# A change to a kernel

A Trainium2 kernel in raw Bass. Each change is traced through the code before it is run; then its result is given, and at the end why.

## The inputs

From the reference program:

~~~python
kernel_name = 'mk_decoder_postln_d2_seqx_r4_266c80'
~~~

The reference program's inputs, by name, type and shape:

~~~text
x: float32 [16, 128, 256]
ctx_1024: float32 [16, 128, 256]
L0_attn_q: float32 [256]
L0_attn_k: float32 [256]
L0_attn_log_decay: float32 [16]
L0_attn_norm_weight: float32 [256]
L0_attn_o_w: float32 [256, 256]
L0_xattn_Wq: float32 [256, 256]
L0_xattn_bq: float32 [256]
L0_xattn_Wk: float32 [256, 256]
L0_xattn_bk: float32 [256]
L0_xattn_Wv: float32 [256, 256]
L0_xattn_bv: float32 [256]
L0_xattn_Wo: float32 [256, 256]
L0_xattn_bo: float32 [256]
L0_ffn_w_gate: float32 [704, 256]
L0_ffn_w_up: float32 [704, 256]
L0_ffn_w_down: float32 [256, 704]
L1_attn_gamma1: float32 [256]
L1_attn_beta1: float32 [256]
L1_attn_wq: float32 [256, 16, 16]
L1_attn_wk: float32 [256, 16, 16]
L1_attn_wv: float32 [256, 16, 16]
L1_attn_wo: float32 [16, 16, 256]
L1_attn_w1: float32 [256, 1024]
L1_attn_b1: float32 [1024]
L1_attn_w2: float32 [1024, 256]
L1_attn_b2: float32 [256]
L1_xattn_Wq: float32 [256, 256]
L1_xattn_bq: float32 [256]
L1_xattn_Wk: float32 [256, 256]
L1_xattn_bk: float32 [256]
L1_xattn_Wv: float32 [256, 256]
L1_xattn_bv: float32 [256]
L1_xattn_Wo: float32 [256, 256]
L1_xattn_bo: float32 [256]
L1_ffn_gate_w: float32 [256, 8]
L1_ffn_gate_b: float32 [8]
L1_ffn_w1: float32 [8, 256, 512]
L1_ffn_b1: float32 [8, 512]
L1_ffn_w2: float32 [8, 512, 256]
L1_ffn_b2: float32 [8, 256]
~~~

## The kernel

This version passes the check below. Parts that the changes do not touch are left out, as marked.

~~~python
from contextlib import ExitStack
import numpy as np
import concourse.bass as bass
from concourse import mybir
ALU = mybir.AluOpType
ACT = mybir.ActivationFunctionType
AX = mybir.AxisListType
F32 = mybir.dt.float32
U32 = mybir.dt.uint32
P = 128
B = 16
D = 256
H = 16
DH = D // H
NS = 4
HC = P // DH
F0 = 704
F0C = 6
FH = F0 // 2
F1 = 1024
F1C = F1 // P
E = 8
EH = 512
EHC = EH // P
UP = 2 * EH + EHC
EW_N = UP + EHC * D
VP = 384
LC = 272
STAB = 0.001
NLN = 7
NQ = 3
BIG = float(2 ** 22)
ROUND = float(2 ** 23)
BELOW = 1.0 - 2.0 ** -23
HR = 32
NR = P // HR
NC = H // NR
VO = 24
BATCHES = [range(0, 8), range(8, 16)]
REGION = [len(b) * P for b in BATCHES]
TILES = [2 * len(b) + E - 1 for b in BATCHES]
NTMAX = max(TILES)
NEW = 2
ZROWS = 2048
HOP = 0.1
START_BANK = 7
WCOLS = [("oT", 2 * D), ("q0", 2 * D), ("kv0", 4 * D), ("o0", 2 * D),
         ("q1", 2 * D), ("kv1", 4 * D), ("wo1", 2 * D), ("w1", 2 * F1), ("w2", F1C * D),
         ("q2", 2 * D), ("kv2", 4 * D), ("o2", 2 * D), ("gate", 2 * E)]
ROWS = [("bkv0", 2 * D), ("bq0", D), ("bo0", D), ("b2", D), ("bkv2", 2 * D), ("bq2", D), ("bo2", D),
        ("gb", E)]
COLS = [("q", 2), ("k", 2), ("ld", 2), ("nw", 2), ("gamma", 2), ("beta", 2), ("b1", F1C)]
CONST = [("cos", DH), ("sin", DH), ("ident", P), ("block", P), ("mask8", HC), ("iota", E), ("kkeep", 1),
         ("kminus", 1), ("before", P), ("region0", E), ("region1", E), ("tiles", NTMAX)]
def spans(table):
    at, out = 0, {}
    for name, n in table:
        out[name] = (at, at + n)
        at += n
    return out, at
class Fill:
    def __init__(self, at, prior, full, out, also=0):
        self.at, self.prior, self.full, self.out, self.also = at, prior, full, out, also
class Banks:
    def __init__(self):
        self.full, self.out = [0] * 8, [0] * 8
        self.open = [(b, 0) for b in range(8)]
    def use(self, at, n, tiled):
        prior = {}
        for b in range(at, at + n):
            home, value = self.open[b]
            prior[home] = max(value, prior.get(home, 0))
        self.full[at] += 1
        if tiled:
            self.full[at + 1] += 1
        self.out[at] += 1
        for b in range(at, at + n):
            self.open[b] = (at, self.out[at])
        return Fill(at, prior, self.full[at], self.out[at], self.full[at + 1] if tiled else 0)
class Program:
    def __init__(self, e, own):
        self.e, self.own, self.n, self.passed = e, own, 0, {}
    def wait_ge(self, sem, value):
        if value > self.passed.get(sem.name, 0):
            self.passed[sem.name] = value
            self.e.wait_ge(sem, value)
    def step(self, ins):
        self.n += 1
        ins.then_inc(self.own, 1)
        return self.n
    def after(self, n):
        self.wait_ge(self.own, n)
def piece(pe=0.0, fills=(), work=(), needs=(), alone=False):
    return pe, fills, work, needs, alone
def plan_attention(n, a, rope):
    K, V, Q = (n, "xT", a), (n, "kv", a), (n, "q", a)
    load = a and n + NS < B
    yield piece(2.1, [K, V], [("d", 0.76, V), ("A", 0.38, K), *[("s", 0.5, None)] * load])
    yield piece(0.95, [Q], [("p", 0.72, (n, "bo", a)), ("D", 0.42, Q)])
# ... lines 100 to 113 left out
def plan_sample(n):
    y, gu, w1 = (n, "y"), [(n, "gu", j) for j in range(2)], [(n, "w1", j) for j in range(2)]
    yield piece(work=[("D", 0.72, None), ("A", 0.7, None)], needs=[(n, "x")], alone=n < NS)
    yield piece(1.31, [y], [("D", 0.15, None), ("p", 0.57, (n, "root")), ("A", 0.37, y)])
    yield piece(work=[("D", 1.34, None), ("P", 0.57, None)], needs=[(n, "root")])
# ... lines 119 to 138 left out
    yield piece(work=[("p", 0.72, (n, "twice")), ("D", 0.41, None)])
    load = n + NS < B
    yield piece(0.25, [(n, "nT", 1)], [*[("s", 0.5, None), ("l", 3.2, (n + NS, "x"))] * load, ("A", 0.8, (n, "nT", 1))])
    yield piece(1.79, w1[:1], [("A", 1.14, w1[0])])
    yield piece(1.79, w1[1:], [("A", 1.14, w1[1])], [(n, "nT", 1)], True)
# ... lines 144 to 147 left out
def plan_slot(s):
    for n in range(s, B, NS):
        yield from plan_sample(n)
def plan_weights():
    for i in range(9):
        yield piece(work=[("D", 2.25, None), ("A", 0.63, ("abs", i))], needs=[("w4", i // 4), *[("wq", i - 2)] * (i > 1)],
                    alone=True)
        yield piece(work=[("D", 1.4, None), ("P", 1.2, ("wq", i)) if i % 2 else ("D", 0.7, ("wq", i))],
                    needs=[("abs", i)])
    for i in range(2):
        for c in range(2):
            f = [("W", "wgu", i, c, j) for j in range(2)]
            yield piece(0.9, f, [("A", 0.42, f[0]), ("A", 0.42, "wgu" if i and c else f[1])],
                        [("wq", j) for j in range(4 + 4 * i)])
    for i in range(0, F0C, 2):
        f = [("W", "wdn", i + j) for j in range(2)]
        yield piece(0.82, f, [("A", 0.37, f[0]), ("A", 0.37, f[1])], [("wq", 8)])
    yield piece(work=[("S", 0.5, "wdn")])
def plan_router():
    for b, samples in enumerate(BATCHES):
        for n in samples:
            yield piece(0.25, [(n, "x6T")], [("A", 0.36, (n, "x6T"))], [(n, "done", 1)])
            yield piece(0.37, [(n, "lg")], [("D", 0.2, (n, "lg")), ("D", 0.4, None), ("A", 0.21, None)])
            yield piece(work=[("D", 1.9, None)])
            yield piece(0.4, [(n, "rank")], [("D", 0.78, (n, "rank")), ("P", 2.32, None), ("L", 2.6, (n, "sent"))])
        yield piece(work=[("D", 4.0, ("table", b))])
TILE_OF = [(b, j) for b in range(len(BATCHES)) for j in range(TILES[b])]
FIRST = [sum(TILES[:b]) for b in range(len(BATCHES))]
# ... lines 176 to 202 left out
def plan_moe():
    batch = {n: b for b, samples in enumerate(BATCHES) for n in samples}
    for what, x in moe_turns():
        xT, h, y = (("M", k, x) for k in ("xT", "h", "y"))
        if what in ("rows", "load up", "load down"):
            b = TILE_OF[x][0]
            before = {"rows": ("f", "M", "xT", x - 2), "load up": ("M", "h", x - 2), "load down": ("f", "M", "y", x - 2)}
            yield piece(work=[("S", 0.6 if what == "load down" else 1.1, None),
                              ("L", {"rows": 3.2, "load up": 4.6, "load down": 5.0}[what], (what, x))], alone=True,
                        needs=[("table", b), *[(n, "sent") for n in BATCHES[b]], *[before[what]] * (x > 1)])
        elif what == "turn":
            yield piece(0.3, [xT], [("D", 0.43, xT)], [("rows", x)], True)
        elif what == "up":
            yield piece(1.85, [h], [("A", 1.48, h)], [xT, ("load up", x)], True)
        elif what == "down":
            yield piece(1.78, [y], [("D", 0.43, y)], [h, ("load down", x), *[("stored", x - 2)] * (x > 1)], True)
        elif what == "store":
            yield piece(work=[("S", 0.5, None), ("L", 5.0, ("stored", x))], needs=[y], alone=True)
        elif what == "gates":
            yield piece(0.13, [(x, "gT")], [("A", 0.33, (x, "gT"))], [("table", batch[x])], True)
        elif what == "bias":
            yield piece(0.5, [(x, "b2")], [("D", 0.43, (x, "b2"))], [(x, "gT"), *((n, "sent") for n in BATCHES[batch[x]])],
                        True)
        elif what == "fetch":
            b = batch[x]
            end = FIRST[b] + TILES[b]
            first = x == 0 or b == len(BATCHES) - 1
            yield piece(work=[("P", 2.1, None), ("L", 2.6, (x, "fetched"))], alone=True,
                        needs=[("stored", end - 1), ("stored", end - 2), *[(x - 1, "joined")] * (not first)])
        elif what == "join":
            yield piece(work=[("D", 1.75, (x, "joined")), ("P", 0.57, (x, "root2"))], needs=[(x, "fetched"), (x, "b2")],
                        alone=True)
        else:
            yield piece(work=[("D", 0.41, None), ("S", 0.5, None)], needs=[(x, "root2")], alone=True)
class Work:
    def __init__(self, part, at, engine, before, needs, fills=()):
        self.part, self.at, self.engine, self.before, self.needs = part, at, engine, before, needs
        self.fills, self.steps, self.end = fills, [], None
def works_of(part, pieces):
    chain, out = None, []
    for at, (pe, fills, work, needs, alone) in enumerate(pieces):
        chain, new = None if alone else chain, True
        for engine, us, name in [("PE", pe, None)] * (pe > 0) + list(work):
            if not (out and out[-1].at == at and out[-1].engine == engine):
                out.append(Work(part, at, engine.upper(), chain, list(needs) if new or alone else [],
                                fills if engine == "PE" else ()))
            out[-1].steps.append((us, name))
            if engine.isupper():
                chain, new = out[-1], False
    return out
PAIRS = {"score": True, "prob": True, "gu": False, "hqT": False}
def orders_of(parts, there):
    queues = []
    for p, pieces in enumerate(parts):
        queues.append({})
        for x in works_of(p, pieces):
            queues[p].setdefault(x.engine, []).append(x)
    banks, fills, where, empty, free = Banks(), {}, {}, [0.0] * 8, {}
    empty[START_BANK], start = 5.0, banks.use(START_BANK, 1, False)
    order = {engine: [] for engine in ("PE", "D", "A", "P", "S")}
    done = {engine: [0] * len(parts) for engine in order}
    never = 1e9
    def places(names, now):
        left, at, out = list(empty), now, []
        for name in names:
            if name[1] in PAIRS:
                b = min(range(7), key=lambda b: (max(left[b:b + 2]), b % 2))
                n = 2
            else:
                at = max(at, min(left) + HOP)
                b = min((b for b in range(8) if left[b] + HOP <= at), key=lambda b: (left[b ^ 1] + HOP <= at, -left[b]),
                        default=0)
                n = 1
            at = max(at, max(left[b:b + n]) + HOP)
            left[b:b + n] = [never] * n
            out.append((b, n))
        return at, out
    while True:
        best = None
        for p, q in enumerate(queues):
            for engine, line in q.items():
                x = line[0]
                if x.before is not None and x.before.end is None or any(name not in there for name in x.needs):
                    continue
                ready = max([0.0] + [there[name] + HOP for name in x.needs])
                if x.before is not None:
                    ready = max(ready, x.before.end + (2 * HOP if x.before.engine == "PE" else HOP))
                at, spots = ready if engine == "L" else max(ready, free.get(engine, 0.0)), []
                if x.fills:
                    at, spots = places(x.fills, at)
                rank = (round(at, 3), p == len(parts) - 1, ready)
                if at < never and (best is None or rank < best[0]):
                    best = rank, x, at, spots
        if best is None:
            break
        rank, x, at, spots = best
        for name, (b, n) in zip(x.fills, spots):
            empty[b:b + n], where[name] = [never] * n, (b, n)
            fills.setdefault(name[0], {})[name[1] if len(name) == 2 else name[1:]] = banks.use(b, n, n > 1 and PAIRS[name[1]])
        for us, name in x.steps:
            at += us
            if name is not None:
                there[name] = at
            if name in where:
                b, n = where[name]
                empty[b:b + n] = [at] * n
        for name in x.fills:
            there["f", *name] = at + HOP
        x.end = at
        if x.engine != "L":
            free[x.engine] = at
            order[x.engine] += [x.part] * (x.at + 1 - done[x.engine][x.part])
            done[x.engine][x.part] = x.at + 1
        q = queues[x.part]
        q[x.engine].pop(0)
        if not q[x.engine]:
            del q[x.engine]
    return order, fills, start
def decoder_kernel(nc, xg, xTg, cTg, wts, w4gu, w4dn, rows, cols, const, moe_w, moe_b2, zeros, out):
    W, nW = spans(WCOLS)
    R, nR = spans(ROWS)
    C, nC = spans(COLS)
    T, nT = spans(CONST)
    there = {(s, "x"): 4.5 + 4.0 * s for s in range(NS)} | {("w4", i): 16.0 + 3.0 * i for i in range(3)}
    order, fills, start_fill = orders_of([*(plan_slot(s) for s in range(NS)), plan_weights(), plan_router(), plan_moe()],
                                         there)
    U, M, WU = fills, fills["M"], fills["W"]
    with ExitStack() as ctx:
        def sb(name, *shape, dtype=F32):
            return ctx.enter_context(nc.sbuf_tensor(name, [P, *shape], dtype))
        def sem(name):
            return ctx.enter_context(nc.semaphore(name))
        def sems(name, n=NS):
            return [sem(f"{name}{i}") for i in range(n)]
        wall = sb("wall", nW)
        w = lambda name: wall[:, W[name][0]:W[name][1]]
        wgu = sb("wgu", 2, 2 * F0)
        wdn = sb("wdn", F0C, D)
        row = sb("row", nR)
        col = sb("col", nC)
        cst = sb("cst", nT)
        r = lambda name: row[:, R[name][0]:R[name][1]]
        c_ = lambda name: col[:, C[name][0]:C[name][1]]
        k_ = lambda name: cst[:, T[name][0]:T[name][1]]
        ident = k_("ident")
        mask8 = k_("mask8")
        ones = sb("ones", P)
        mhalf = sb("mhalf", 1)
        lam = sb("lam", 2)
        par = sb("par", 8)
        XA, XB, Z, Y, AT = (sb(name, NS, D) for name in ("XA", "XB", "Z", "Y", "AT"))
        XT = sb("XT", NS, 2, P)
        cT = sb("cT", NS, 2, P)
        VS = sb("VS", NS, VP)
        PT = [sb(f"PT{s}", 2048) for s in range(NS)]
        KB = [sb(f"KB{s}", 1024) for s in range(NS)]
        stat = sb("stat", NS, 9)
        sm = sb("sm", NS, 2, 3, 24)
        X6 = sb("X6", B, D)
        x6T = sb("x6T", 2, P)
        b2m = sb("b2m", D)
        gT = sb("gT", P)
        EW = [sb(f"EW{i}", EW_N) for i in range(NEW)]
        XS = [sb(f"XS{i}", D) for i in range(2)]
        XST = [sb(f"XST{i}", 2, P) for i in range(2)]
        HM = [sb(f"HM{i}", EHC, P) for i in range(2)]
        YB = [sb(f"YB{i}", D) for i in range(2)]
        G = [sb(f"G{i}", D) for i in range(2)]
        mv2 = sb("mv2", B, 9)
        lg = sb("lg", E)
        pr = sb("pr", E)
        gm = sb("gm", 2)
        mx8 = sb("mx8", B, 8)
        ix8 = sb("ix8", 8, dtype=U32)
        ixf = sb("ixf", 2)
        sel = sb("sel", B, 2, E)
        mask = sb("mask", E)
        gates = sb("gates", B, E)
        pos = sb("pos", 2, E)
        posf = sb("posf", B, 2)
        idx = sb("idx", B, 2, dtype=U32)
        back_idx = sb("back_idx", B, 2, dtype=U32)
        base = sb("base", len(BATCHES), E)
        cnt = sb("cnt", 3, E)
        below = sb("below", NTMAX, E)
        tcol = sb("tcol", 3, NTMAX)
        tab = [sb(f"tab{b}", 2, TILES[b], dtype=U32) for b in range(len(BATCHES))]
        ps = ctx.enter_context(nc.psum_tensor("ps", [P, 8, 512], F32))
        xs_d = [nc.dram_tensor(f"xs_d{b}", (E * REGION[b] + TILES[b] * P, D), F32, kind="Internal").ap()
                for b in range(len(BATCHES))]
        ys_d = [nc.dram_tensor(f"ys_d{b}", (TILES[b] * P, D), F32, kind="Internal").ap()
                for b in range(len(BATCHES))]
        filled, emptied = sems("filled", 8), sems("emptied", 8)
        ld_col, ld_cst, ld_row, ld_dn, ld_b2 = (sem("ld_" + n) for n in ("col", "cst", "row", "dn", "b2"))
        ld_w, ld_gu, ld_xT, ld_x, ld_c = sems("ld_w", 3), sems("ld_gu", 2), sems("ld_xT"), sems("ld_x"), sems("ld_c")
        ld_up, ld_down, ld_xs = sems("ld_up", NEW), sems("ld_down", NEW), sems("ld_xs", 2)
        stored, zeroed = sem("stored"), sem("zeroed")
        memsets, lam_exp, par_qk, oT_ready, lam_ready = (sem(n) for n in (
            "memsets", "lam_exp", "par_qk", "oT_ready", "lam_ready"))
        (scanned, squared, ss_ready, rs_ready, var_ready, root_ready, normed, turned, roped, with_bo, xn_ready,
         abs_ready, xq_ready, silu_ready, hy_ready, hq_ready, k1_ready, twice_ready,
         gelu_ready) = (sems(n) for n in (
             "scanned", "squared", "ss_ready", "rs_ready", "var_ready", "root_ready", "normed", "turned", "roped",
             "with_bo", "xn_ready", "abs_ready", "xq_ready", "silu_ready", "hy_ready", "hq_ready", "k1_ready", "twice_ready", "gelu_ready"))
        wxn_ready, wabs_ready, wy_ready, wq_even, wq_odd = (sem(n) for n in (
            "wxn_ready", "wabs_ready", "wy_ready", "wq_even", "wq_odd"))
        lg_ready, pr_ready, mask_ready, idx_ready, tab_ready, back_ready, var6, root6, out_ready = (sem(n) for n in (
            "lg_ready", "pr_ready", "mask_ready", "idx_ready", "tab_ready", "back_ready", "var6", "root6", "out_ready"))
        scattered, ys_stored = sems("scattered", len(BATCHES)), sems("ys_stored", 2)
        gathered, joined = sems("gathered", 2), sems("joined", 2)
        gathered_last = sems("gathered_last", len(BATCHES[-1]) // 2)
        vector_step = sem("vector_step")
        def v3(ap, n):
            return ap.rearrange("p (a b) -> p a b", b=n)
        def bc(ap, *shape):
            return ap.to_broadcast([ap.shape[0], *shape])
        def slot(n):
            return n % NS
        def turn(n):
            return n // NS
        def norm_count(n, k):
            return turn(n) * NLN + k + 1
        def half(s, j):
            return PT[s][:, j * 1024:(j + 1) * 1024]
        def rowsK(s):
            return PT[s][:, 0:NC * P]
        def rowsQ(s):
            return PT[s][:, NC * P:2 * NC * P]
        def padded(ap):
            return ap.rearrange("p (h d) -> p h d", d=HR)
        def KT(s):
            return KB[s][:, 0:NC * P]
        def QT(s):
            return KB[s][:, NC * P:2 * NC * P]
        def xT_in(s):
            return v3(Y[:, s, :], P)
        def qpT(s):
            return v3(KB[s][:, 0:2 * P], P)
        def V1(s):
            return v3(PT[s][:, 0:2 * (P + 1)], P + 1)
        def S1(s):
            return v3(PT[s][:, LC:2 * LC], LC // 2)
        kw = [min(P, F0 - k * P) for k in range(F0C)]
        spare = X6[:, :, :].rearrange("p a b -> p (a b)")
        raw = [(EW[0][:, 0:F0C * D], F0C * D), (EW[1][:, 0:F0C * D], F0C * D), (spare[:, 0:2 * F0], 2 * F0)]
        wq_tmp = [spare[:, 1408 + 1024 * i:1408 + 1024 * (i + 1)] for i in range(2)]
        ws = spare[:, 3456:3456 + 192].rearrange("p (a b c) -> p a b c", a=2, b=3)
        wq_parts = [(i, lo, min(512, n - lo)) for i, (_, n) in enumerate(raw) for lo in range(0, n, 512)]
        gu_ready = WU["wgu", 1, 1, 1]
        dn_ready = WU["wdn", F0C - 1]
        batch_of = {n: b for b, samples in enumerate(BATCHES) for n in samples}
        def rows_back(b, n, i):
            if b < len(BATCHES) - 1:
                return G[i][:, :]
            j = 2 * (n - BATCHES[b][0]) + i
            return EW[j // 8][:, j % 8 * D:(j % 8 + 1) * D]
        def claim(k, u):
            for b, n in u.prior.items():
                k.wait_ge(emptied[b], n)
        def mm(k, o, pairs):
            for i, (a, b) in enumerate(pairs):
                last = k.e.matmul(o, a, b, start=(i == 0), stop=(i == len(pairs) - 1))
            return last
        def pe_transpose(k, u, src, n=2):
            for c in range(n):
                last = k.e.transpose(ps[:, u.at, c * P:(c + 1) * P], src[:, c * P:(c + 1) * P], ident)
            last.then_inc(filled[u.at], 1)
        def pe_scores(k, pair, lhsT, rhs, rows_):
            for c in range(NC):
                for n in range(NR):
                    lane, at = slice(n * HR, n * HR + rows_), pair[n // 2].at + n % 2
                    last = k.e.matmul(ps[:, at, c * P:(c + 1) * P], lhsT[lane, c * P:(c + 1) * P],
                                      rhs[lane, c * P:(c + 1) * P], start=True, stop=True)
                    if c == NC - 1:
                        last.then_inc(filled[at], 1)
        def pe_attention(k, n, a, X, rope):
# ... lines 479 to 499 left out
            for name, made, src in (("kT", "kv", rowsK(s)), ("qT", "q", rowsQ(s))):
# ... lines 501 to 504 left out
                else:
                    k.wait_ge(emptied[x.at], x.out)
                k.wait_ge(memsets, 4 + NS)
                pe_transpose(k, u, src, NC)
            yield
# ... lines 510 to 551 left out
        def pe_turn_affine(k, n, j, ln):
            s, u = slot(n), U[n]["nT", j]
            claim(k, u)
            k.wait_ge(normed[s], norm_count(n, ln))
            pe_transpose(k, u, Y[:, s, :])
# ... lines 557 to 674 left out
        def pe_weights(k):
# ... lines 676 to 678 left out
            for i in range(2):
                rows6 = v3(raw[i][0], D)
                for c in range(2):
                    for j in range(2):
# ... lines 683 to 690 left out
                    yield
            rows2 = v3(raw[2][0], F0)
            for m in range(F0C):
                u = WU["wdn", m]
# ... lines 695 to 765 left out
        def pe_start(k):
            u = start_fill
            k.wait_ge(par_qk, 1)
            k.wait_ge(ld_cst, 16)
            k.e.matmul(ps[:, u.at, 0:2], k_("block"), par[:, 0:2], start=True, stop=True).then_inc(filled[u.at], 1)
        def dve_stats(k, v, src, var):
            e = k.e
            k.after(k.step(e.bn_stats(v[:, 0:6], src)))
            k.after(k.step(e.bn_aggr(v[:, 6:8], v[:, 0:6])))
            return e.tensor_scalar(v[:, 8:9], v[:, 7:8], var, None, ALU.add)
        def dve_norm_stats(k, s, src, eps=1e-5):
            dve_stats(k, stat[:, s, :], src, eps).then_inc(var_ready[s], 1)
        def dve_norm(k, n, ln, src, dst):
            s = slot(n)
            v = stat[:, s, :]
            k.wait_ge(root_ready[s], norm_count(n, ln))
            k.e.tensor_scalar(dst, src, v[:, 6:7], v[:, 7:8], ALU.subtract, ALU.mult).then_inc(normed[s], 1)
        def dve_fp4_head(k, src, n, tmp, small, xn_sem):
            e, m = k.e, n // DH
            am, sc, ri = (small(j)[:, 0:m] for j in range(3))
            k.after(k.step(e.tensor_reduce(am, v3(src, DH), AX.X, ALU.max, apply_absolute_value=True)))
            k.after(k.step(e.tensor_scalar(sc, am, -1.0 / 6.0, -1e-12, ALU.mult, ALU.min)))
            k.after(k.step(e.reciprocal(ri, sc)))
            k.after(k.step(e.tensor_scalar(ri, ri, -BELOW, None, ALU.mult)))
            e.tensor_tensor(v3(tmp[:, 0:n], DH), v3(src, DH), bc(ri.unsqueeze(2), m, DH), ALU.mult).then_inc(xn_sem, 1)
        def dve_fp4_tail(k, n, tmp):
            e, xn, y = k.e, tmp[:, 0:n], tmp[:, 512:512 + n]
            k.after(k.step(e.scalar_tensor_tensor(out=xn, in0=y, scalar=1.5 * BIG, in1=xn, op0=ALU.max, op1=ALU.add)))
            return e.scalar_tensor_tensor(out=y, in0=y, scalar=1.5 * BIG, in1=xn, op0=ALU.max, op1=ALU.subtract)
        def dve_fp4_scale(k, dst, n, tmp, small):
            m = n // DH
            return k.e.tensor_tensor(v3(dst, DH), v3(tmp[:, 512:512 + n], DH),
                                     bc(small(1)[:, 0:m].unsqueeze(2), m, DH), ALU.mult)
        def dve_attention(k, n, a, X, rope, xout):
            e, s, u_ = k.e, slot(n), U[n]
            bkv, bq = r("bkv" + "02"[a]), r("bq" + "02"[a])
            u = u_["kv", a]
            k.wait_ge(ld_row, 16)
            k.wait_ge(memsets, 4 + NS)
            k.wait_ge(filled[u.at], u.full)
            dst = v3(AT[:, s, :], DH) if rope else padded(rowsK(s))[:, :, 0:DH]
# ... lines 807 to 959 left out
        def dve_weights(k):
            for i, (f, lo, width) in enumerate(wq_parts):
                part, tmp, small = raw[f][0][:, lo:lo + width], wq_tmp[i % 2], lambda j: ws[:, i % 2, j, :]
                k.wait_ge((*ld_gu, ld_dn)[f], 16)
                if i >= 2:
                    k.wait_ge(wq_odd if i % 2 else wq_even, i // 2)
# ... lines 966 to 1103 left out
        def act_copy(k, u, dst):
            k.wait_ge(filled[u.at], u.full)
            k.e.copy(dst, v3(ps[:, u.at, 0:D], P)).then_inc(emptied[u.at], 1)
        def act_abs(k, n, tmp, xn_sem, abs_sem, count):
            k.wait_ge(xn_sem, count)
            k.e.activation(tmp[:, 512:512 + n], tmp[:, 0:n], ACT.Abs, scale=BIG).then_inc(abs_sem, 1)
# ... lines 1110 to 1144 left out
        def act_turn_affine(k, n, j):
            s, u = slot(n), U[n]["nT", j]
            k.wait_ge(filled[u.at], u.full)
            for c in range(2):
                ins = k.e.activation(XT[:, s, c, :], ps[:, u.at, c * P:(c + 1) * P], ACT.Identity,
                                     scale=c_("gamma")[:, c:c + 1], bias=c_("beta")[:, c:c + 1])
            ins.then_inc(emptied[u.at], 1)
# ... lines 1152 to 1165 left out
            yield from act_attention(k, n, 0, True)
            act_abs(k, D, half(s, 0), xn_ready[s], abs_ready[s], turn(n) * NQ + 1)
            yield
            yield
            act_copy(k, u_["xqT"], XT[:, s, :, :])
            yield
            for j in range(2):
                u = u_["gu", j]
                k.wait_ge(filled[u.at], u.full)
                e.activation(KB[s][:, j * FH:(j + 1) * FH], ps[:, u.at, 0:FH], ACT.Silu).then_inc(silu_ready[s], 1)
                yield
            act_abs(k, FH, half(s, 0), xn_ready[s], abs_ready[s], turn(n) * NQ + 2)
            yield
            yield
            act_abs(k, FH, half(s, 1), xn_ready[s], abs_ready[s], turn(n) * NQ + 3)
            yield
            u, hT = u_["hqT"], v3(PT[s][:, 0:F0C * P], P)
            k.wait_ge(filled[u.at], u.full)
            e.copy(hT[:, 0:4, :], v3(ps[:, u.at, :], P))
            e.copy(hT[:, 4, :], ps[:, u.at + 1, 0:P])
            e.copy(hT[0:kw[5], 5, :], ps[0:kw[5], u.at + 1, P:2 * P]).then_inc(emptied[u.at], 1)
            yield
            yield
            yield
            yield
            act_turn_affine(k, n, 0)
            yield
            u = u_["kv1"]
            k.wait_ge(k1_ready[s], turn(n) + 1)
            e.copy(V1(s)[:, :, 0:P], v3(ps[:, u.at, D:2 * D], P)).then_inc(emptied[u.at], 1)
            yield
            yield
            yield
            act_copy(k, u_["a1T"], XT[:, s, :, :])
            yield
            yield
            yield
            act_turn_affine(k, n, 1)
            yield
            hT = v3(half(s, 0), P)
            for m in range(2):
                u = u_["w1", m]
                k.wait_ge(filled[u.at], u.full)
                for j in range(4):
                    i = 4 * m + j
                    ins = e.activation(hT[:, i, :], ps[:, u.at, j * P:(j + 1) * P], ACT.Gelu, bias=c_("b1")[:, i:i + 1])
                ins.then_inc(emptied[u.at], 1)
                yield
            u = u_["w2"]
            k.wait_ge(emptied[u.at], u.out)
            e.activation(Z[:, s, :], Z[:, s, :], ACT.Gelu).then_inc(gelu_ready[s], 1)
            yield
            yield
            yield
            yield from act_attention(k, n, 1, False)
        def act_weights(k):
            for i, (f, lo, width) in enumerate(wq_parts):
                act_abs(k, width, wq_tmp[i % 2], wxn_ready, wabs_ready, i + 1)
                yield
                yield
            for i in range(2):
                for c in range(2):
                    for j in range(2):
                        u, tot = WU["wgu", i, c, j], sum(kw[3 * j:3 * j + 3])
                        at = i * F0 + 3 * j * P
                        k.wait_ge(filled[u.at], u.full)
                        k.e.copy(wgu[:, c, at:at + tot], ps[:, u.at, 0:tot]).then_inc(emptied[u.at], 1)
                    yield
            for i in range(F0C):
                u = WU["wdn", i]
                k.wait_ge(filled[u.at], u.full)
                k.e.copy(wdn[0:kw[i], i, :], ps[0:kw[i], u.at, 0:D]).then_inc(emptied[u.at], 1)
                if i % 2:
                    yield
            yield
        def act_router(k):
            for n in range(B):
                act_copy(k, U[n]["x6T"], x6T[:, :, :])
                yield
                k.wait_ge(lg_ready, n + 1)
                k.e.activation(pr[:, :], lg[:, :], ACT.Exp).then_inc(pr_ready, 1)
                yield
                yield
                yield
                if n == BATCHES[batch_of[n]][-1]:
                    yield
        def act_moe(k):
            for what, x in moe_turns():
                if what == "up":
                    u = M["h", x]
                    k.wait_ge(filled[u.at], u.full)
                    for c4 in range(EHC):
                        lo = 2 * EH + c4
                        ins = k.e.activation(HM[x % 2][:, c4, :], ps[:, u.at, c4 * P:(c4 + 1) * P], ACT.Relu,
                                             bias=EW[x % NEW][:, lo:lo + 1])
                    ins.then_inc(emptied[u.at], 1)
                elif what == "gates":
                    u = U[x]["gT"]
                    k.wait_ge(filled[u.at], u.full)
                    k.e.copy(gT[0:E, :], ps[0:E, u.at, 0:P]).then_inc(emptied[u.at], 1)
                yield
        def act_start(k):
            k.wait_ge(ld_col, 16)
            k.e.activation(lam[:, :], c_("ld"), ACT.Exp, scale=-1.0).then_inc(lam_exp, 1)
        def pool_root(k, v):
            return k.e.tensor_tensor(v[:, 7:8], v[:, 8:9], mhalf[:, :], ALU.pow)
        def pool_norm(k, n, ln):
            s = slot(n)
            k.wait_ge(var_ready[s], norm_count(n, ln))
            pool_root(k, stat[:, s, :]).then_inc(root_ready[s], 1)
        def pool_attention(k, n, a, X, rope):
            e, s, u_ = k.e, slot(n), U[n]
            yield
            x = u_["xT", a]
            k.wait_ge(emptied[x.at], x.out)
            e.tensor_tensor(X[:, s, :], X[:, s, :], r("bo" + "02"[a]), ALU.add).then_inc(with_bo[s], 1)
            yield
            if rope:
                sinb, hf = k_("sin"), DH // 2
                for i, (rows_, made) in enumerate(((AT, "kv"), (Z, "q"))):
                    x = u_[made, a]
                    src, tmp = v3(rows_[:, s, :], DH), v3(Y[:, s, :], DH)
                    k.wait_ge(emptied[x.at], x.out)
                    if i:
                        k.wait_ge(roped[s], turn(n) * 2 + 1)
                    for to, frm in ((0, hf), (hf, 0)):
                        ins = e.tensor_tensor(tmp[:, :, to:to + hf], src[:, :, frm:frm + hf],
                                              bc(sinb[:, to:to + hf].unsqueeze(1), H, hf), ALU.mult)
                    ins.then_inc(turned[s], 1)
                    yield
                yield
            yield
            yield
            yield
            yield
            yield
            yield
            pool_norm(k, n, (1, 6)[a])
            yield
            yield
        def pool_sample(k, n):
            e, s, u_ = k.e, slot(n), U[n]
            yield
            v = sm[:, s, 0, 0, :]
            k.wait_ge(ss_ready[s], turn(n) + 1)
            e.tensor_tensor(v[:, 1:2], v[:, 0:1], mhalf[:, :], ALU.pow).then_inc(rs_ready[s], 1)
            yield
            pool_norm(k, n, 0)
            yield
            yield
            yield from pool_attention(k, n, 0, XB, True)
            yield
            yield
            yield
            yield
            yield
            for j in range(2):
                if j:
                    yield
                h = v3(KB[s][:, j * FH:(j + 1) * FH], DH)
                y, m = v3(half(s, j)[:, 512:512 + FH], DH), FH // DH
                k.wait_ge(hy_ready[s], turn(n) * 2 + j + 1)
                e.tensor_tensor(h, y, bc(sm[:, s, j, 1, 0:m].unsqueeze(2), m, DH), ALU.mult).then_inc(hq_ready[s], 1)
                yield
            yield
            pool_norm(k, n, 2)
            yield
            e.memset(V1(s)[:, :, P:P + 1], 1.0)
            pool_norm(k, n, 3)
            yield
            yield
            yield
            yield
            yield
            yield
            yield
            pool_norm(k, n, 4)
            yield
            u = u_["o1"]
            k.wait_ge(emptied[u.at], u.out)
            e.tensor_tensor(XB[:, s, :], XB[:, s, :], XA[:, s, :], ALU.add).then_inc(twice_ready[s], 1)
            yield
            yield
            yield
            yield
            yield
            pool_norm(k, n, 5)
            yield
            yield
            yield from pool_attention(k, n, 1, XA, False)
        def pool_weights(k):
            for i, (f, lo, width) in enumerate(wq_parts):
                yield
                if i % 2:
                    m = width // DH
                    part, y = v3(raw[f][0][:, lo:lo + width], DH), v3(wq_tmp[1][:, 512:512 + width], DH)
                    k.wait_ge(wy_ready, i // 2 + 1)
                    k.e.tensor_tensor(part, y, bc(ws[:, 1, 1, 0:m].unsqueeze(2), m, DH), ALU.mult).then_inc(wq_odd, 1)
                yield
            for piece in range(4 + F0C // 2 + 1):
                yield
        def pool_router(k):
            for n in range(B):
                b = batch_of[n]
                yield
                yield
                yield
                k.wait_ge(zeroed, 16 * len(zero_parts))
                k.wait_ge(idx_ready, n + 1)
                for i in range(2):
                    k.e.indirect_dma_start(xs_d[b], bass.IndirectOffsetOnAxis(ap=idx[:, n, i:i + 1], axis=0),
                                           X6[:, n, :], None).then_inc(scattered[b], 16)
                yield
                if n == BATCHES[b][-1]:
                    yield
        def pool_moe(k):
            for what, x in moe_turns():
                if what == "fetch":
                    b = batch_of[x]
                    done = FIRST[b] + TILES[b]
                    k.wait_ge(back_ready, b + 1)
                    k.wait_ge(ys_stored[0], 16 * ((done + 1) // 2))
                    k.wait_ge(ys_stored[1], 16 * (done // 2))
                    last = b == len(BATCHES) - 1
                    for i in range(2):
                        if x and not last:
                            k.wait_ge(joined[i], x)
                        k.e.indirect_dma_start(rows_back(b, x, i), None, ys_d[b],
                                               bass.IndirectOffsetOnAxis(ap=back_idx[:, x, i:i + 1], axis=0)).then_inc(
                            gathered_last[(x - BATCHES[b][0]) // 2] if last else gathered[i], 16)
                elif what == "join":
                    k.wait_ge(var6, x + 1)
                    pool_root(k, mv2[:, x, :]).then_inc(root6, 1)
                yield
        def pool_start(k):
            e = k.e
            e.memset(mhalf[:, :], -0.5).then_inc(memsets, 1)
            e.memset(ones[:, :], 1.0).then_inc(memsets, 1)
            e.memset(VS[:, :, :], 0.0).then_inc(memsets, 1)
            k.wait_ge(memsets, 3)
            e.memset(VS[:, :, 0:H * (DH + 1)].rearrange("p t (h d) -> p t h d", h=H)[:, :, :, DH],
                     1.0).then_inc(memsets, 1)
            for s in range(NS):
                e.memset(PT[s][:, 0:2 * NC * P], 0.0).then_inc(memsets, 1)
        def rows_of(ap, n):
            return ap[n * P:(n + 1) * P, :]
        zero_parts = [(b, lo, min(ZROWS, E * REGION[b] + TILES[b] * P - lo)) for b in range(len(BATCHES))
                      for lo in range(0, E * REGION[b] + TILES[b] * P, ZROWS)]
        def sp_xT(k, n):
            k.e.dma_start(Y[:, slot(n), :], rows_of(xTg, n)).then_inc(ld_xT[slot(n)], 16)
        def sp_rows(k, n):
            k.e.dma_start(XA[:, slot(n), :], rows_of(xg, n)).then_inc(ld_x[slot(n)], 16)
        def sp_ctx(k, n):
            k.e.dma_start(cT[:, slot(n), :, :].rearrange("p a b -> p (a b)"), rows_of(cTg, n)).then_inc(ld_c[slot(n)], 16)
        def sp_attention(k, n, a, rope):
            load = a and n + NS < B
            if load:
                u = U[n]["kv", 1]
                k.wait_ge(filled[u.at], u.full)
                sp_ctx(k, n + NS)
            for piece in range(2 + 3 * rope + 7):
                yield
            if load:
                u = U[n]["o", 1]
                k.wait_ge(emptied[u.at], u.out)
                sp_rows(k, n + NS)
            yield
        def sp_sample(k, n):
            for piece in range(4):
                yield
            yield from sp_attention(k, n, 0, True)
            for piece in range(19):
                yield
            if n + NS < B:
                u = U[n]["nT", 1]
                k.wait_ge(filled[u.at], u.full)
                sp_xT(k, n + NS)
            for piece in range(6):
                yield
            yield from sp_attention(k, n, 1, False)
        def sp_weights(k):
            for piece in range(2 * len(wq_parts) + 4 + F0C // 2):
                yield
            u = WU["wdn", F0C - 1]
            k.wait_ge(filled[u.at], u.full)
            k.e.dma_start(b2m[0:E, :], moe_b2).then_inc(ld_b2, 16)
            yield
        def sp_router(k):
            for piece in range(4 * B + len(BATCHES)):
                yield
        def sp_moe(k):
            expert = {}
            for what, x in moe_turns():
                if what in ("rows", "load up", "load down"):
                    b, j = TILE_OF[x]
                    k.wait_ge(tab_ready, b + 1)
                if what == "rows":
                    k.wait_ge(scattered[b], 32 * len(BATCHES[b]))
                    if x >= 2:
                        u = M["xT", x - 2]
                        k.wait_ge(filled[u.at], u.full)
                    v = k.e.value_load(tab[b][0:1, 0, j:j + 1], min_val=0, max_val=E * REGION[b] + (TILES[b] - 1) * P)
                    k.e.dma_start(XS[x % 2][:, :], xs_d[b][bass.ds(v, P), :]).then_inc(ld_xs[x % 2], 16)
                elif what == "load up":
                    if x >= NEW:
                        u = M["h", x - NEW]
                        k.wait_ge(emptied[u.at], u.out)
                    expert[x] = k.e.value_load(tab[b][0:1, 1, j:j + 1], min_val=0, max_val=(E - 1) * P)
                    k.e.dma_start(EW[x % NEW][:, 0:UP], moe_w[bass.ds(expert[x], P), 0:UP]).then_inc(ld_up[x % NEW], 16)
                elif what == "load down":
                    if x >= NEW:
                        u = M["y", x - NEW]
                        k.wait_ge(filled[u.at], u.full)
                    k.e.dma_start(EW[x % NEW][:, UP:EW_N], moe_w[bass.ds(expert[x], P), UP:EW_N]).then_inc(
                        ld_down[x % NEW], 16)
                elif what == "store":
                    b, j = TILE_OF[x]
                    u = M["y", x]
                    k.wait_ge(emptied[u.at], u.out)
                    k.e.dma_start(rows_of(ys_d[b], j), YB[x % 2][:, :]).then_inc(ys_stored[x % 2], 16)
                elif what == "finish":
                    k.wait_ge(out_ready, x + 1)
                    k.e.dma_start(rows_of(out, x), X6[:, x, :]).then_inc(stored, 16)
                yield
        def sp_start(k):
            e = k.e
            w0, w1_ = W["oT"][1], W["o0"][1]
            e.dma_start(col[:, :], cols).then_inc(ld_col, 16)
            sp_xT(k, 0)
            e.dma_start(cst[:, :], const).then_inc(ld_cst, 16)
            e.dma_start(wall[:, 0:w0], wts[:, 0:w0]).then_inc(ld_w[0], 16)
            sp_rows(k, 0)
            sp_ctx(k, 0)
            e.dma_start(wall[:, w0:w1_], wts[:, w0:w1_]).then_inc(ld_w[1], 16)
            e.dma_start(row[:, :], rows.partition_broadcast(P)).then_inc(ld_row, 16)
            for i in range(2):
                e.dma_start(raw[i][0], w4gu[i]).then_inc(ld_gu[i], 16)
            e.dma_start(raw[2][0], w4dn).then_inc(ld_dn, 16)
            for s in range(1, NS):
                sp_xT(k, s)
                sp_rows(k, s)
                sp_ctx(k, s)
            e.dma_start(wall[:, w1_:], wts[:, w1_:]).then_inc(ld_w[2], 16)
            for b, lo, n in zero_parts:
                e.dma_start(xs_d[b][lo:lo + n, :], zeros[0:n, :]).then_inc(zeroed, 16)
        def in_order(engine, parts):
            for who in order[engine]:
                next(parts[who], None)
            for part in parts:
                for piece in part:
                    pass
        def slots_of(k, sample):
            def one(s):
                for n in range(s, B, NS):
                    yield from sample(k, n)
            return [one(s) for s in range(NS)]
        block = ctx.enter_context(nc.Block())
        @block.tensor
        def _(e):
            k = Program(e, None)
            pe_start(k)
            in_order("PE", [*slots_of(k, pe_sample), pe_weights(k), pe_router(k), pe_moe(k)])
        @block.vector
        def _(e):
            k = Program(e, vector_step)
            dve_start(k)
            in_order("D", [*slots_of(k, dve_sample), dve_weights(k), dve_router(k), dve_moe(k)])
        @block.scalar
        def _(e):
            k = Program(e, None)
            act_start(k)
            in_order("A", [*slots_of(k, act_sample), act_weights(k), act_router(k), act_moe(k)])
        @block.gpsimd
        def _(e):
            k = Program(e, None)
            pool_start(k)
            in_order("P", [*slots_of(k, pool_sample), pool_weights(k), pool_router(k), pool_moe(k)])
        @block.sync
        def _(e):
            k = Program(e, None)
            sp_start(k)
            in_order("S", [*slots_of(k, sp_sample), sp_weights(k), sp_router(k), sp_moe(k)])
            k.wait_ge(stored, 16 * B)
def kernel(**inputs):
    import concourse.bacc as bacc
    from concourse.bass_utils import run_bass_kernel_spmd
    a = {k: np.asarray(v) for k, v in inputs.items()}
    def chunks(m):
        n = m.shape[0] // P
        return m.reshape(n, P, -1).transpose(1, 0, 2).reshape(P, -1)
    def vec(v):
        return v.reshape(-1, P).T
    def image_t(m):
        return m.reshape(B, P, 2, P).transpose(0, 3, 2, 1).reshape(B * P, D)
    cat = np.concatenate
    w = {"oT": a["L0_attn_o_w"].T, "q0": a["L0_xattn_Wq"].T,
         "kv0": cat([a["L0_xattn_Wk"].T, a["L0_xattn_Wv"].T], 1), "o0": a["L0_xattn_Wo"].T,
         "q1": a["L1_attn_wq"].reshape(D, D),
         "kv1": cat([a["L1_attn_wk"].reshape(D, D), a["L1_attn_wv"].reshape(D, D)], 1),
         "wo1": a["L1_attn_wo"].reshape(D, D), "w1": a["L1_attn_w1"], "w2": a["L1_attn_w2"],
         "q2": a["L1_xattn_Wq"].T, "kv2": cat([a["L1_xattn_Wk"].T, a["L1_xattn_Wv"].T], 1),
         "o2": a["L1_xattn_Wo"].T, "gate": a["L1_ffn_gate_w"]}
    rows = {"bkv0": cat([a["L0_xattn_bk"], a["L0_xattn_bv"]]), "bq0": a["L0_xattn_bq"],
            "bo0": a["L0_xattn_bo"], "b2": a["L1_attn_b2"],
            "bkv2": cat([a["L1_xattn_bk"], a["L1_xattn_bv"]]), "bq2": a["L1_xattn_bq"],
            "bo2": a["L1_xattn_bo"], "gb": a["L1_ffn_gate_b"]}
    cols = {"q": vec(a["L0_attn_q"]), "k": vec(a["L0_attn_k"]),
            "ld": vec(np.repeat(a["L0_attn_log_decay"], DH)), "nw": vec(a["L0_attn_norm_weight"]),
            "gamma": vec(a["L1_attn_gamma1"]), "beta": vec(a["L1_attn_beta1"]), "b1": vec(a["L1_attn_b1"])}
    pad = lambda m: cat([m, np.zeros((F0C * P - F0, D), np.float32)], 0)
    w4gu = np.stack([chunks(pad(a["L0_ffn_w_gate"])), chunks(pad(a["L0_ffn_w_up"]))])
    w4dn = chunks(a["L0_ffn_w_down"])
    moe = cat([a["L1_ffn_w1"].reshape(E, 2, P, EH).transpose(0, 2, 1, 3).reshape(E * P, 2 * EH),
               a["L1_ffn_b1"].reshape(E, EHC, P).transpose(0, 2, 1).reshape(E * P, EHC),
               a["L1_ffn_w2"].reshape(E, EHC, P, D).transpose(0, 2, 1, 3).reshape(E * P, EHC * D)], 1)
    inv = 1.0 / 10000.0 ** (np.arange(0, DH, 2, dtype=np.float32) / DH)
    ang = np.arange(P, dtype=np.float32)[:, None] * inv.astype(np.float32)[None, :]
    cos = np.cos(cat([ang, ang], 1)).astype(np.float32)
    sin = np.sin(cat([ang, ang], 1)).astype(np.float32)
    sin[:, :DH // 2] = -sin[:, :DH // 2]
    head = np.arange(P) // DH
    const = {"cos": cos, "sin": sin, "ident": np.eye(P, dtype=np.float32),
             "block": (head[:, None] == head[None, :]).astype(np.float32),
             "mask8": (head[:, None] == np.arange(HC)[None, :]).astype(np.float32),
             "iota": np.tile(np.arange(E, dtype=np.float32), (P, 1)),
             "before": np.triu(np.ones((P, P), np.float32), 1),
             "region0": np.tile(np.arange(E, dtype=np.float32) * REGION[0], (P, 1)),
             "region1": np.tile(np.arange(E, dtype=np.float32) * REGION[1], (P, 1)),
             "tiles": np.tile(np.arange(NTMAX, dtype=np.float32), (P, 1)),
             "kkeep": (np.arange(P) % HR < DH).astype(np.float32)[:, None],
             "kminus": -(np.arange(P) % HR == DH).astype(np.float32)[:, None]}
    arrays = {
        "xg": a["x"].reshape(B * P, D), "xTg": image_t(a["x"]), "cTg": image_t(a["ctx_1024"]),
        "wts": cat([chunks(w[n]) for n, _ in WCOLS], 1), "w4gu": w4gu, "w4dn": w4dn,
        "rows": cat([rows[n] for n, _ in ROWS]), "cols": cat([cols[n] for n, _ in COLS], 1),
        "const": cat([const[n] for n, _ in CONST], 1), "moe_w": moe, "moe_b2": a["L1_ffn_b2"],
        "zeros": np.zeros((ZROWS, D), np.float32),
    }
    arrays = {k: np.ascontiguousarray(v) for k, v in arrays.items()}
    nc = bacc.Bacc("TRN2", target_bir_lowering=False, num_devices=1)
    args = [nc.dram_tensor(k, v.shape, mybir.dt.from_np(v.dtype), kind="ExternalInput").ap()
            for k, v in arrays.items()]
    args.append(nc.dram_tensor("out", (B * P, D), F32, kind="ExternalOutput").ap())
    decoder_kernel(nc, *args)
    res = run_bass_kernel_spmd(nc, [arrays], core_ids=[0]).results[0]["out"]
    return res.reshape(B, P, D)
~~~

## The check

Each version is built for the chip and then run in the instruction-level simulator with its race detector on. The run must end, and the outputs must be finite and agree with the reference within bounds. A version can fail by a data race, a semaphore race, a deadlock, NaN or inf, wrong values, a read of memory that it has not written, or a refusal by the build. The simulator fills memory that was never written with NaN and refuses most reads of bytes that still belong to an earlier tile. The race detector takes semaphore waits and drains, with what follows from them, as order. Queue order serves between TensorE's matmuls and transposes, except in the row-tile case below; on another engine it does not order a compute instruction's write after an earlier compute instruction's read, whatever the distance. It also counts as data races, when nothing orders them, two engines on one PSUM bank and 32-partition quadrant, reads included; two matmuls from different row tiles of one tiling mode into one bank and quadrant; and two Pool instructions in which different Q7 cores both read or both write the same 16 partitions, the cores being counted from each operand's start partition. A wait on an engine's compute instruction covers its earlier compute instructions. Most reads of SBUF or PSUM bytes last written under another tensor's name are refused, padding included.

## Change 1, to the kernel above

~~~diff
--- before.py
+++ after.py
@@ -323,7 +323,7 @@
     R, nR = spans(ROWS)
     C, nC = spans(COLS)
     T, nT = spans(CONST)
-    there = {(s, "x"): 4.5 + 4.0 * s for s in range(NS)} | {("w4", i): 16.0 + 3.0 * i for i in range(3)}
+    there = {(s, "x"): 6.5 + 2.0 * s for s in range(NS)} | {("w4", i): 18.0 + 4.0 * i for i in range(3)}
     order, fills, start_fill = orders_of([*(plan_slot(s) for s in range(NS)), plan_weights(), plan_router(), plan_moe()],
                                          there)
     U, M, WU = fills, fills["M"], fills["W"]
@@ -1494,17 +1494,18 @@
             sp_xT(k, 0)
             e.dma_start(cst[:, :], const).then_inc(ld_cst, 16)
             e.dma_start(wall[:, 0:w0], wts[:, 0:w0]).then_inc(ld_w[0], 16)
-            sp_rows(k, 0)
+            for s in range(1, NS):
+                sp_xT(k, s)
+                sp_rows(k, s - 1)
             sp_ctx(k, 0)
             e.dma_start(wall[:, w0:w1_], wts[:, w0:w1_]).then_inc(ld_w[1], 16)
             e.dma_start(row[:, :], rows.partition_broadcast(P)).then_inc(ld_row, 16)
-            for i in range(2):
-                e.dma_start(raw[i][0], w4gu[i]).then_inc(ld_gu[i], 16)
+            sp_rows(k, NS - 1)
+            e.dma_start(raw[0][0], w4gu[0]).then_inc(ld_gu[0], 16)
+            for s in range(1, NS):
+                sp_ctx(k, s)
+            e.dma_start(raw[1][0], w4gu[1]).then_inc(ld_gu[1], 16)
             e.dma_start(raw[2][0], w4dn).then_inc(ld_dn, 16)
-            for s in range(1, NS):
-                sp_xT(k, s)
-                sp_rows(k, s)
-                sp_ctx(k, s)
             e.dma_start(wall[:, w1_:], wts[:, w1_:]).then_inc(ld_w[2], 16)
             for b, lo, n in zero_parts:
                 e.dma_start(xs_d[b][lo:lo + n, :], zeros[0:n, :]).then_inc(zeroed, 16)
~~~

### Trace

1. Hunks.
 - Hunk 1 alters the guessed arrival times in `there`: `(s, "x")` goes from 4.5, 8.5, 12.5, 16.5 to 6.5, 8.5, 10.5, 12.5, and `("w4", i)` from 16, 19, 22 to 18, 22, 26. They feed `orders_of`, so engine orders and PSUM banks may change.
 - Hunk 2 reorders SP loads in `sp_start`: Y, XA and cT slots, EW[0], EW[1], X6 as `spare`, with semaphores `ld_xT`, `ld_x`, `ld_c`, `ld_gu`, `ld_dn`. No shape, buffer or increment changes.

2. Is each load still issued exactly once? xT: `sp_xT(k, 0)` stays, and the loop s=1,2,3 issues 1,2,3. Rows: `sp_rows(k, s - 1)` issues 0,1,2, then `sp_rows(k, NS - 1)` issues 3. Context: 0 first, then 1,2,3. Raw: `raw[0]` on `ld_gu[0]`, `raw[1]` on `ld_gu[1]`, `raw[2]` on `ld_dn`. So each of `ld_xT[s]`, `ld_x[s]`, `ld_c[s]` gets 16 once at start, as before. None is lost or doubled.

3. Can two of these DMAs collide in flight? Destinations include Y[:, s], XA[:, s] and cT[:, s] for distinct s, then EW[0][0:1536], EW[1][0:1536], X6 flat [0:1408], and wall slices split at `w0` and `w1_`. All are disjoint. DMA queue order gives no completion order, according to the Trainium skill's DMA page, and none is needed among disjoint writes.

4. Did a reader rely on the old issue position? A wait on one DMA's semaphore says nothing of another DMA, so a reader needs its own. Printed: `k.wait_ge((*ld_gu, ld_dn)[f], 16)` in `dve_weights`, `k.wait_ge(ld_cst, 16)` in `pe_start`, `k.wait_ge(ld_row, 16)` in `dve_attention`. Part i=3 has f=1 and waits on `ld_gu[1]`; i=8 has f=2 and waits on `ld_dn`. The reads behind `ld_xT`, `ld_x` and `ld_c` lie in lines left out.

5. Can SP stall inside the moved code? `sp_start` contains no wait and precedes `in_order("S", ...)`. All start loads are therefore issued whatever the new order says, and a late `raw[1]` only delays DVE.

6. Does the planner misjudge the weights? Part i=3 reads `raw[1]`, while `needs=[("w4", i // 4)...]` gives index 0, planned at 18. That is only an estimate; the hardware wait of step 4 holds the engine, and a DMA waits on no compute here. It costs time, not correctness.

7. Do bank numbers and counts follow a new order? In `orders_of`, PE work is chosen, then `banks.use(b, n, ...)` runs in that same choice order, recording `prior` for each bank. `order["PE"]` receives the same sequence, and `claim` waits `emptied[b]` up to `prior`. Take the first claim of bank 7: `start_fill` leaves `open[7] = (7, 1)`, so it waits `emptied[7] >= 1`. A pair at b=3 sets `open[3]` and `open[4]` to home 3, so a later single at 4 waits `emptied[3]`. At the last trip the values are just higher. Both assignment and waits are recomputed, so a shifted bank brings its waits along.

8. Could the new interleaving make two increments meet one wait? Sample semaphores are per slot, with counts from `turn(n)`; a slot's samples run serially in `slots_of`. `filled[b]` and `emptied[b]` increments of successive fills are separated by `claim`. Weight semaphores have one part: `wq_odd` comes from Pool and `wq_even` is separate.

9. Could the reorder reuse shared memory early? EW[0] and EW[1] serve the weights and then the experts. `load up` is planned after `("table", b)` and waits `tab_ready`, which follows routing, hence samples that consumed the quantised weights. X6 doubles as `spare`, 3456+192 = 3648 of 4096 floats; a finished sample must first pass the FFN that needs `dn_ready`, made from that memory. This dependency is by data, not by the guessed times, though the exact waits are in lines left out.

10. Could the greedy planner yield a cyclic order? A work is chosen only when `x.before.end` exists and all `needs` are in `there`; slots stay sequential, so each engine order follows the modelled dependencies. Should it get stuck on banks, `if best is None: break` would leave fills missing and the build would raise KeyError. Banks empty when the consuming step ends, and bank ends depend on modelled chains. Parts of `plan_attention` and `plan_sample` are left out, so this cannot be replayed; nothing printed shows a trap.

11. Weighing: step 2 shows identical load counts, and step 7 shows waits derived from the new order. The riskiest item is the recomputed interleaving, where some unmodelled real dependency could deadlock; the claim on `u.prior` closes the bank reuse. The riskiest moved access is `raw[1]`, closed by `k.wait_ge((*ld_gu, ld_dn)[f], 16)`. The forecast is a pass, with deadlock as the main alternative.

Verdict before the run: it passes the check (chance of passing: 84 in 100).

### Result

The version failed with a data race.

~~~text
RaceCondition: Single-core race (core 0)
READ(row) without proper synchronization with prior op WRITE(row) that updates ld_row to 16, but this READ only waited on ld_row >= 0. The prior op is SDMA packets on HWDGE queue of SP (qSPDynamicHW) engines 0,1,2,3,4,5,6,7,8,9,10,11,12,13,14,15 (#12 on engine 0).
Prior Instruction I-11974 :  SP DMACopy out=[dt.float32@row_set:[[2312, 128], [1, 2312]]] in=[dt.float32@rows_set:[[0, 128], [1, 2312]]] queue=qSPDynamicHW mode=Copy oob_is_err=True cce_op=AluOpType.bypass single_packet=False ant_dge_precooked=True  update:S[ld_row]+=16
Current Instruction I-11160 :  PL TensorTensor wait:S[emptied6]>=2 out=[dt.float32@XB_set:[[1024, 128], [1, 256]]] in=[dt.float32@XB_set:[[1024, 128], [1, 256]], dt.float32@row_set+768:[[2312, 128], [1, 256]]] op=AluOpType.add  update:S[with_bo0]++1
~~~

## Trying a fix

Pool's bias add in `pool_attention` reads `row` at 768, where `bo0` begins (512 for `bkv0` plus 256 for `bq0`). Its output `XB` and `with_bo0` mark slot 0. It waits only on `emptied6` >= 2, and in this version that wait brings no order after the `row` load. The wait on `ld_row` that step 4 quotes belongs to DVE; Pool never waits on that semaphore. `emptied[x.at]` answers for the `xT` fill, which is planned as emptied by ACT, so order after the load came, likely, only through other engines' earlier waits. The change's loop of `sp_xT` and `sp_rows` moves `row` from the eighth to the thirteenth DMA (#12), and `there` changes the planned order. A repair must give Pool its own wait before the add, which serves `bo2` too. Restoring the issue position would order nothing.

~~~diff
--- before.py
+++ after.py
@@ -1279,4 +1279,5 @@
             x = u_["xT", a]
             k.wait_ge(emptied[x.at], x.out)
+            k.wait_ge(ld_row, 16)
             e.tensor_tensor(X[:, s, :], X[:, s, :], r("bo" + "02"[a]), ALU.add).then_inc(with_bo[s], 1)
             yield
~~~

Pool now waits for the full 16 of the only DMA that raises `ld_row`, so every bias add follows the load; `Program.wait_ge` emits the wait once. `sp_start` waits on nothing, so the wait cannot deadlock, and no count changes. Pool's `sin` reads are ordered through `pe_start`'s wait on `ld_cst` and the later `filled` and `emptied` waits. The remaining risk is another read in a left-out line whose order was equally accidental. Chance of passing: 85 in 100.

The patched version passed the check.

The run confirms that Pool's own wait cures the fault; the patched version was not run on a chip. The patch adds only order that the read needs and keeps both hunks; which hunk exposed the read no run tested. "Restoring the issue position would order nothing" is too absolute: a later load's full count can cover an earlier one. So is "must give Pool its own wait": a semaphore chain from another engine's wait on the load would serve too. The "likely" on the earlier order guesses at left-out lines.

## Why change 1 failed

The deciding rule is the Trainium skill's DMA page: the full completion increment, not a smaller count, shows that the data has landed. A read of what an SP load brings must come after such a wait, or after one on a later load's full count that covers it, on its own engine or through a semaphore chain. In the passing kernel the same add stood without its own wait, so some chain must have protected it, through another engine's wait on `ld_row`, such as DVE's, or through the semaphore of a later load. Which one cannot be read from the printed lines. A chip may read the bias before its bytes arrive and add wrong values; not run.

The trace in hindsight. Step 4 went wrong. It stated that "a reader needs its own" wait, then listed `k.wait_ge(ld_row, 16)` "in `dve_attention`" and never listed the other readers of `row`. Its claim that a wait on one DMA's semaphore "says nothing of another DMA" was also too absolute: the Trainium skill's DMA page says that the increment lands only after every earlier write from that SDMA engine. The full count of a later 16-engine load can thus cover an earlier load, and moving loads can remove such cover. `pool_attention` is printed in full, and its bias add follows a wait on `emptied` alone.

Step 1 left `row` out of the loads whose place hunk 2 changes, although five more loads now precede it. Steps 7 and 8 checked bank claims and counts, and did not ask which reads of loaded data relied on the old interleaving. Step 11 repeated the gap: its main alternative was a deadlock, not an unordered read. It also called `raw[1]` the riskiest moved access, although that load has its own wait and `row` had none on Pool. The patched version adds the one that was missing.

The counts in steps 2, 3, 6 and 9 hold on recount. The exact loss of the incidental order could not be replayed, but the missing wait was visible before the run.

To carry over. When a change moves loads or reshuffles a planned multi-engine order, list every engine that reads each DMA-loaded buffer and find, in front of that read, the wait on that load's semaphore or on a later load's full count that covers it; a wait on another engine protects only if a semaphore chain carries it over in the new order.
